# A change to a kernel

A Trainium2 kernel in raw Bass. Each change is traced through the code before it is run; then its result is given, and at the end why.

## The inputs

From the reference program:

~~~python
kernel_name = 'mk_decoder_preln_d1_seqx_r4_662c4c'
~~~

The reference program's inputs, by name, type and shape:

~~~text
x: float32 [8, 512, 512]
ctx_512: float32 [8, 1601, 128]
L0_xattn_Wq: float32 [512, 512]
L0_xattn_Wkv_expand: float32 [1024, 128]
L0_xattn_Wout: float32 [512, 512]
L0_ffn_w_gate: float32 [2048, 512]
L0_ffn_w_up: float32 [2048, 512]
L0_ffn_w_down: float32 [512, 2048]
~~~

## The kernel

This version passes the check below. Parts that the changes do not touch are left out, as marked.

~~~python
from contextlib import ExitStack
import concourse.bass as bass
from concourse import mybir
from concourse.alu_op_type import AluOpType as ALU
F32 = mybir.dt.float32
F32R = mybir.dt.float32r
I32 = mybir.dt.int32
BF16 = mybir.dt.bfloat16
FP8 = mybir.dt.float8e4
ACT = mybir.ActivationFunctionType
AX_X = mybir.AxisListType.X
P = 128
EPS = 1e-5
EXPONENT = 0x7F800000
TINY = 2.0 ** -100
BLOCK = 32
MASKED = -(2.0 ** 126)
ACT_SHIFT = 2.0 ** 4
ACT_MAX = 7.5 * 2.0 ** -6
W_ROUND = 1.5 * 2.0 ** 22
W_MAX = 6.0
INTER_LAG = 3
RING = 4
def psum_plan(T, OC):
    plan = {s: [] for s in ("T", "O", "A", "B", "C0", "C1")}
    for a in range(2):
# ... lines 27 to 40 left out
    for oc in range(OC):
        plan["TO"[oc % 2]] += [("q", oc), ("k", oc), ("outT", oc)]
        for qt in range(T):
# ... lines 44 to 60 left out
def decoder_layer(nc, x, ctx_t, wq_t, wkv_t, wo_t, w_gate, w_up, w_down, out):
    B, N, D = x.shape
    L = ctx_t.shape[1]
    I = w_gate.shape[0]
    T = N // P
    C = D // P
    OC = C
    H = 16
    HD = D // H
    IC = I // P
    HALF = P // 2
    PAIR = 2 * HD
    SCALE = float(HD) ** -0.5
    CH = 512
    WT = w_gate.shape[0] // P
# ... lines 76 to 79 left out
    with es:
        def sb(name, shape, dt=F32):
            return es.enter_context(nc.sbuf_tensor(name, shape, dt))
        def sem(name):
            return es.enter_context(nc.semaphore(name))
# ... lines 85 to 90 left out
        ident = sb("ident", [P, P])
        ident_b = sb("ident_b", [P, P], BF16)
        causal_b = sb("causal_b", [P, P], BF16)
        parity = sb("parity", [P, H])
        minus_half = sb("minus_half", [P, 1])
        x_in = sb("x_in", [P, T, D])
        ctx_in = sb("ctx_in", [P, N])
        ctx_hl = sb("ctx_hl", [P, 2, N], F32R)
        x_res = sb("x_res", [P, T, D])
        xn = sb("xn", [P, T, D])
        out_n = xn
        stats = sb("stats", [P, 3 * T, 6])
        moments = sb("moments", [P, 3 * T, 2])
        var_eps = sb("var_eps", [P, 3 * T])
        rstd = sb("rstd", [P, 3 * T])
        blockdiag = sb("blockdiag", [P, 2, C, 4 * HALF])
        mx1 = sb("mx1", [P, 2, H])
        sum1 = sb("sum1", [P, 2, H])
        rcp1 = sb("rcp1", [P, 2, H])
        nmx2 = sb("nmx2", [P, OC * T, 4])
        sum2 = sb("sum2", [P, OC * T, 4])
        rcp2 = sb("rcp2", [P, OC * T, 4])
        recip_t = sb("recip_t", [P, 2, N])
        recip_x = sb("recip_x", [P, 2, P])
        def phase(*wanted):
            with ExitStack() as room:
                return [room.enter_context(nc.sbuf_tensor(name, shape, dt)) for name, shape, dt in wanted]
        v_own, x_t, s1, p1, pt1, tmp1, o1_t = phase(
            ("v_own", [P, T, D], F32),
            ("x_t", [P, 2, D], F32),
            ("s1", [P, 2, 1024], F32),
            ("p1", [P, 2, 1024], F32),
            ("pt1", [P, 2, 1024], F32),
            ("tmp1", [P, 2, D], F32),
            ("o1_t", [P, 2, D], F32))
        q_st, k_st, p2, q_hl, x_t2, k_hl, pt2, v_sb = phase(
            ("q_st", [3 * HD, 2, 4, N], F32R),
            ("k_st", [3 * HD, 2, 4, N], F32R),
            ("p2", [P, 4, N], F32),
            ("q_hl", [P, 2, N], F32R),
            ("x_t2", [P, 2, C, N], F32R),
            ("k_hl", [P, 2, N], F32R),
            ("pt2", [P, 4, N], F32),
            ("v_sb", [P, T, D], F32))
        inter, scaled, silu, q8, iq, iq_t, xq, xq_t, top, scale6, rscale = phase(
            ("inter", [P, RING, CH], F32),
            ("scaled", [P, RING + 1, CH], F32),
            ("silu", [P, 2, CH], F32),
            ("q8", [P, RING + 2, CH], FP8),
            ("iq", [P, RING, CH], BF16),
            ("iq_t", [P, RING, CH], BF16),
            ("xq", [P, 2, D], BF16),
            ("xq_t", [P, 2, D], BF16),
            ("top", [P, RING + 1, CH // BLOCK], F32),
            ("scale6", [P, RING + 2, CH // BLOCK], F32),
            ("rscale", [P, RING + 1, CH // BLOCK], F32))
        w_raw, w_y, w_pow, w_sum, w_clip, w_q, w_top, w_s, w_r = phase(
            ("w_raw", [P, 2, 3, D], F32), ("w_y", [P, 2, 3, D], F32), ("w_pow", [P, 3, D], F32),
            ("w_sum", [P, 3, D], F32), ("w_clip", [P, 2, 3, D], F32), ("w_q", [P, 2, 3, D], BF16),
            ("w_top", [P, 2, 3 * D // BLOCK], F32), ("w_s", [P, 2, 3 * D // BLOCK], F32),
            ("w_r", [P, 2, 3 * D // BLOCK], F32))
        wq_raw, wkv_raw = phase(("wq_raw", [P, C, D], F32), ("wkv_raw", [P, 2 * D], F32))
        psum = es.enter_context(nc.psum_tensor("psum", [P, 8, 512], F32))
        SLOT = {"T": psum[:, 0:1], "O": psum[:, 1:2], "A": psum[:, 2:4], "B": psum[:, 4:6],
                "C0": psum[:, 6:7], "C1": psum[:, 7:8]}
        filled = {s: sem(f"filled_{s}") for s in SLOT}
        freed = {s: sem(f"freed_{s}") for s in SLOT}
        def where(label):
            return SLOT[slot_of[label][0]]
        def until_free(pe, label):
            s, k = slot_of[label]
            if k:
                pe.wait_ge(freed[s], k)
        def fill_done(ins, label):
            ins.then_inc(filled[slot_of[label][0]], 1)
        def until_filled(eng, label):
            s, k = slot_of[label]
            eng.wait_ge(filled[s], k + 1)
        def until_freed(eng, label):
            s, k = slot_of[label]
            eng.wait_ge(freed[s], k + 1)
        def free(ins, label):
            ins.then_inc(freed[slot_of[label][0]], 1)
        consts_done = sem("consts_done")
        pool_chain = sem("pool_chain")
        s_load = sem("s_load")
        x_loaded, ctx_loaded = sem("x_loaded"), sem("ctx_loaded")
        signals = (
            "var_ready",
            "rstd_ready",
            "dve_chain",
            "ctx_high", "ctx_ready",
            "xn1_ready", "own_ready", "s1_ready", "p1_ready", "rcp1_ready", "x1_ready",
            "xn2_ready", "xt2_high", "xt2_ready",
            "qk_high", "stacked0", "stacked1",
            "nmx_ready", "p2_ready", "values_done", "rx_ready",
            "scale_x", "q8x_ready", "xq_ready",
            "silu_ready", "scales_ready", "scaled_ready", "q8_ready", "iq_ready",
            "out_ready", "stored")
        S = {name: sem(name) for name in signals}
        per_batch = list(S.values()) + list(filled.values()) + list(freed.values()) + [x_loaded, ctx_loaded]
        def next_round():
            nc.all_engine_barrier()
            nc.gpsimd.dma_reset()
            for s in per_batch:
                nc.gpsimd.sem_clear(s)
            nc.all_engine_barrier()
        x_dram = x.rearrange("b (t p e) d -> b e p t d", t=T, e=2)
        out_dram = out.rearrange("b (t p e) d -> b e p t d", t=T, e=2)
        wq_loaded, wkv_loaded, wo_loaded, w_high = (sem(n) for n in ("wq_loaded", "wkv_loaded", "wo_loaded", "w_high"))
        with nc.Block() as block:
            @block.sync
            def _(sp):
                sp.dma_start(wq_raw[:], wq_t.rearrange("(c p) n -> p c n", p=P)).then_inc(wq_loaded, 16)
                sp.dma_start(wkv_raw[:], wkv_t).then_inc(wkv_loaded, 16)
                sp.dma_start(wo_sb[:], wo_t.rearrange("(c p) n -> p c n", p=P)).then_inc(wo_loaded, 16)
                for e in range(2):
                    sp.dma_start(x_in[e * HALF:(e + 1) * HALF], x_dram[0, e]).then_inc(wo_loaded, 16)
                sp.dma_start(ctx_in[:], ctx_t[0]).then_inc(wo_loaded, 16)
                sp.wait_ge(wo_loaded, 64)
            @block.scalar
            def _(act):
                act.wait_ge(wq_loaded, 16)
                act.copy(wq_hl[:, 0], wq_raw[:]).then_inc(w_high, 1)
                act.wait_ge(wkv_loaded, 16)
                act.copy(wkv_hl[:, 0], wkv_raw[:]).then_inc(w_high, 1)
            @block.vector
            def _(dve):
                dve.memset(blockdiag[:], 0.0).then_inc(consts_done, 1)
                dve.wait_ge(w_high, 1)
                dve.tensor_tensor(wq_hl[:, 1], wq_raw[:], wq_hl[:, 0].bitcast(F32), ALU.subtract).then_inc(consts_done, 1)
                dve.wait_ge(w_high, 2)
                dve.tensor_tensor(wkv_hl[:, 1], wkv_raw[:], wkv_hl[:, 0].bitcast(F32),
                                  ALU.subtract).then_inc(consts_done, 1)
            @block.gpsimd
            def _(pool):
                n = [0]
                def link(ins):
                    n[0] += 1
                    ins.then_inc(pool_chain, 1)
                    pool.wait_ge(pool_chain, n[0])
                link(pool.memset(minus_half[:], -0.5))
                for one in (ident, ident_b):
                    link(pool.memset(one[:], 0.0))
                    link(pool.affine_select(out=one[:], in_=one[:], compare_op=ALU.not_equal, fill=1.0,
                                            base=0, pattern=[[-1, P]], channel_multiplier=1))
                link(pool.memset(causal_b[:], 0.0))
                for e in range(2):
                    half = causal_b[e * HALF:(e + 1) * HALF]
                    link(pool.affine_select(out=half, in_=half, compare_op=ALU.is_ge, fill=MASKED, base=e,
                                            pattern=[[-1, P]], channel_multiplier=2))
                link(pool.memset(parity[:], 0.0))
                for e in range(2):
                    link(pool.memset(parity[e * HALF:(e + 1) * HALF, e:H:2], 1.0))
        NB = 3 * D // BLOCK
# ... lines 246 to 251 left out
        def load_weights(eng, k, j):
            eng.dma_start(w_raw[:, j, 0, :], wg_dram[k, j]).then_inc(wl[j], 16)
            eng.dma_start(w_raw[:, j, 1, :], wu_dram[k, j]).then_inc(wl[j], 16)
            eng.dma_start(w_raw[:, j, 2, :].rearrange("p (r c) -> p r c", r=4), wd_dram[k, j]).then_inc(wl[j], 16)
        def flat(ap):
            return ap.rearrange("p a b -> p (a b)")
        def by_block(ap):
            return flat(ap).rearrange("p (n k) -> p n k", k=BLOCK)
        def spread(ap):
            return ap.unsqueeze(2).to_broadcast([P, NB, BLOCK])
        with nc.Fori(0, WT // 2) as k:
            with nc.Block() as block:
                @block.sync
                def _(sp):
                    for j in range(2):
                        load_weights(sp, k, j)
                @block.gpsimd
                def _(pool):
                    for j in range(2):
                        pool.wait_ge(wr_ready, j + 1)
                        pool.tensor_tensor(by_block(w_y[:, j]), by_block(w_raw[:, j]), spread(w_r[:, j]),
                                           ALU.mult).then_inc(wy_ready, 1)
                    for j in range(2):
                        pool.wait_ge(wclip_ready, j + 1)
                        pool.tensor_tensor(by_block(w_q[:, j]), by_block(w_clip[:, j]), spread(w_s[:, j]),
                                           ALU.mult).then_inc(wq_ready, 1)
                @block.vector
                def _(dve):
                    n = [0]
                    def link(ins):
                        n[0] += 1
                        ins.then_inc(w_chain, 1)
                        dve.wait_ge(w_chain, n[0])
                    def scales(j):
                        dve.wait_ge(wl[j], 48)
                        link(dve.tensor_reduce(w_top[:, j], by_block(w_raw[:, j]), AX_X, ALU.max,
                                               apply_absolute_value=True))
                        bits = w_top[:, j].bitcast(I32)
                        link(dve.tensor_scalar(bits, bits, EXPONENT, None, ALU.bitwise_and))
                        link(dve.tensor_scalar(w_s[:, j], w_top[:, j], TINY, 0.25, ALU.max, ALU.mult))
                        dve.reciprocal(w_r[:, j], w_s[:, j]).then_inc(wr_ready, 1)
                    def rounded(j):
                        y = flat(w_y[:, j])
                        dve.wait_ge(wy_ready, j + 1)
                        link(dve.tensor_scalar(flat(w_pow[:]).bitcast(I32), y.bitcast(I32), EXPONENT, None,
                                               ALU.bitwise_and))
                        link(dve.tensor_scalar(flat(w_pow[:]), flat(w_pow[:]), 1.0, W_ROUND, ALU.max, ALU.mult))
                        link(dve.tensor_tensor(flat(w_sum[:]), y, flat(w_pow[:]), ALU.add))
                        link(dve.tensor_tensor(y, flat(w_sum[:]), flat(w_pow[:]), ALU.subtract))
                        dve.tensor_scalar(flat(w_clip[:, j]), y, W_MAX, -W_MAX, ALU.min,
                                          ALU.max).then_inc(wclip_ready, 1)
                    scales(0)
                    scales(1)
                    rounded(0)
                    rounded(1)
                @block.tensor
                def _(pe):
                    for j in range(2):
                        pe.wait_ge(wq_ready, j + 1)
                        for m in range(3):
                            dst = psum[:, 3 * j + m, 0:256].bitcast(BF16)
                            for c in range(4):
                                last = pe.transpose(dst[:, c * P:(c + 1) * P], w_q[:, j, m, c * P:(c + 1) * P],
                                                    ident_b[:])
                            last.then_inc(w_turned, 1)
                @block.scalar
                def _(act):
                    for j in range(2):
                        for m, w in enumerate((wg_sb, wu_sb)):
                            act.wait_ge(w_turned, 3 * j + m + 1)
                            src = psum[:, 3 * j + m, 0:256].bitcast(BF16).rearrange("p (c o) -> p c o", c=4)
                            act.copy(w[:, :, bass.ts(k * 2 + j, P)], src).then_inc(w_stored, 1)
                        act.wait_ge(w_turned, 3 * j + 3)
                        act.copy(wd_sb[:, k * 2 + j, :], psum[:, 3 * j + 2, 0:256].bitcast(BF16)).then_inc(w_stored, 1)
            nc.all_engine_barrier()
            for s in (*wl, w_chain, wy_ready, wr_ready, wclip_ready, wq_ready, w_turned, w_stored):
# ... lines 328 to 331 left out
        def until_values(eng, u):
            oc, qt = units[u]
            if qt == T - 1:
                until_filled(eng, ("outT", oc))
            else:
                eng.wait_ge(S["values_done"], (T - 1) * oc + qt + 1)
        with nc.Fori(0, B) as b:
            with nc.Block() as block:
                @block.sync
                def _(sp):
                    sp.wait_ge(S["x1_ready"], T)
                    for e in range(2):
                        rows = slice(e * HALF, (e + 1) * HALF)
                        sp.dma_start(x_in[rows], x_dram[(b + 1) % B, e]).then_inc(x_loaded, 16)
                    sp.dma_start(ctx_in[:], ctx_t[(b + 1) % B]).then_inc(ctx_loaded, 16)
                    for t in range(T):
                        sp.wait_ge(S["out_ready"], t + 1)
                        for e in range(2):
                            rows = slice(e * HALF, (e + 1) * HALF)
                            sp.dma_start(out_dram[b, e, :, t, :], x_res[rows, t, :]).then_inc(S["stored"], 16)
                    sp.wait_ge(S["stored"], 2 * 16 * T)
                    sp.wait_ge(x_loaded, 32)
                    sp.wait_ge(ctx_loaded, 16)
                @block.gpsimd
                def _(pool):
                    def power(k):
                        pool.wait_ge(S["var_ready"], k + 1)
                        pool.tensor_tensor(rstd[:, k:k + 1], var_eps[:, k:k + 1], minus_half[:],
                                           ALU.pow).then_inc(S["rstd_ready"], 1)
                    def own_values(t):
                        pool.wait_ge(S["xn1_ready"], t + 1)
                        pool.tensor_tensor(v_own[:, t, :].rearrange("p (h d) -> p h d", h=H),
                                           xn[:, t, :].rearrange("p (h d) -> p h d", h=H),
                                           parity[:].unsqueeze(2).to_broadcast([P, H, HD]),
                                           ALU.mult).then_inc(S["own_ready"], 1)
                    def add1(t):
                        until_freed(pool, ("out1T", t))
                        pool.tensor_tensor(x_res[:, t, :], tmp1[:, t % 2, :], x_in[:, t, :],
                                           ALU.add).then_inc(S["x1_ready"], 1)
                    for t in range(T):
                        power(t)
                        own_values(t)
                    for t in range(T):
                        add1(t)
                        power(T + t)
                    for oc in range(OC):
                        if oc >= 2:
                            until_filled(pool, ("scores2", oc - 2, T - 1, 1))
                        for what in "qk":
                            until_freed(pool, (what, oc))
                        for pr in range(2):
                            for hl, st, order in ((q_hl, q_st, (0, 0, 1)), (k_hl, k_st, (0, 1, 0))):
                                for hh in (2 * pr, 2 * pr + 1):
                                    for g, part in enumerate(order):
                                        pool.dma_start(st[g * HD:(g + 1) * HD, oc % 2, hh, :],
                                                       hl[hh * HD:(hh + 1) * HD, part, :]).then_inc(
                                                           S[f"stacked{pr}"], 16)
                    for pr in range(2):
                        pool.wait_ge(S[f"stacked{pr}"], 12 * 16 * OC)
                    def by_scales(dst, src, scales, signal):
                        pool.tensor_tensor(dst.rearrange("p (n k) -> p n k", k=BLOCK),
                                           src.rearrange("p (n k) -> p n k", k=BLOCK),
                                           scales.unsqueeze(2).to_broadcast([P, CH // BLOCK, BLOCK]),
                                           ALU.mult).then_inc(S[signal], 1)
                    def scale_back_x(t):
                        pool.wait_ge(S["q8x_ready"], t + 1)
                        if t >= 2:
                            until_filled(pool, ("xqT", t - 2))
                        by_scales(xq[:, t % 2, :], q8[:, RING + t % 2, :], scale6[:, RING + t % 2, :], "xq_ready")
                    def scale_inter(i):
                        pool.wait_ge(S["scales_ready"], i + 1)
                        if i >= RING:
                            pool.wait_ge(S["q8_ready"], i - RING + 1)
                        by_scales(scaled[:, i % RING, :], inter[:, i % RING, :], rscale[:, i % RING, :],
                                  "scaled_ready")
                    def scale_back(i):
                        pool.wait_ge(S["q8_ready"], i + 1)
                        if i >= RING:
                            until_filled(pool, ("interT", i - RING))
                        by_scales(iq[:, i % RING, :], q8[:, i % RING, :], scale6[:, i % RING, :], "iq_ready")
# ... lines 412 to 423 left out
                def _(dve):
                    n = [0]
                    def link(ins):
                        n[0] += 1
                        ins.then_inc(S["dve_chain"], 1)
                        dve.wait_ge(S["dve_chain"], n[0])
                    def moments_of(src, k):
                        link(dve.bn_stats(stats[:, k, :], src))
                        link(dve.bn_aggr(moments[:, k, :], stats[:, k, :]))
                        dve.tensor_scalar(var_eps[:, k:k + 1], moments[:, k, 1:2], EPS, None,
                                          ALU.add).then_inc(S["var_ready"], 1)
                    def normalise(src, dst, k):
                        dve.wait_ge(S["rstd_ready"], k + 1)
                        return dve.tensor_scalar(dst, src, moments[:, k, 0:1], rstd[:, k:k + 1],
                                                 ALU.subtract, ALU.mult)
# ... lines 439 to 441 left out
                    dve.tensor_tensor(ctx_hl[:, 1, :], ctx_in[:], ctx_hl[:, 0, :].bitcast(F32),
                                      ALU.subtract).then_inc(S["ctx_ready"], 1)
                    for t in range(T):
                        normalise(x_in[:, t, :], xn[:, t, :], t).then_inc(S["xn1_ready"], 1)
                    def shift1(t):
                        sc = where(("scores1", t)).rearrange("p a (h k) -> p (a h) k", k=HALF)
                        until_filled(dve, ("scores1", t))
                        link(dve.tensor_reduce(mx1[:, t % 2, :], sc, AX_X, ALU.max))
                        if t >= 2:
                            dve.wait_ge(S["p1_ready"], t - 1)
                        free(dve.tensor_tensor(s1[:, t % 2, :].rearrange("p (h k) -> p h k", h=H), sc,
                                               mx1[:, t % 2, :].unsqueeze(2).to_broadcast([P, H, HALF]),
                                               ALU.subtract), ("scores1", t))
                    def sums1(t):
                        dve.wait_ge(S["p1_ready"], t + 1)
                        link(dve.tensor_reduce(sum1[:, t % 2, :], p1[:, t % 2, :].rearrange("p (h k) -> p h k", h=H),
                                               AX_X, ALU.add))
                        link(dve.reciprocal(rcp1[:, t % 2, :], sum1[:, t % 2, :]))
                        dve.tensor_tensor(rcp1[:, t % 2, :], rcp1[:, t % 2, :], parity[:],
                                          ALU.mult).then_inc(S["rcp1_ready"], 1)
                    def scale1(t):
                        label = ("out1T", t)
                        until_filled(dve, label)
                        dve.wait_ge(S["rcp1_ready"], t + 1)
                        if t >= 2:
                            dve.wait_ge(S["x1_ready"], t - 1)
                        free(dve.tensor_tensor(tmp1[:, t % 2, :].rearrange("p (h d) -> p h d", h=H),
                                          where(label)[:, 0, :].rearrange("p (h d) -> p h d", h=H),
                                          rcp1[:, t % 2, :].unsqueeze(2).to_broadcast([P, H, HD]),
                                          ALU.mult), label)
                    def low_xt2(t):
                        dve.wait_ge(S["xt2_high"], t + 1)
                        cols = slice(t * P, (t + 1) * P)
                        free(dve.tensor_tensor(x_t2[:, 1, :, cols],
                                               where(("xT2", t))[:, 0, :].rearrange("p (c k) -> p c k", c=C),
                                               x_t2[:, 0, :, cols].bitcast(F32), ALU.subtract), ("xT2", t))
                    def normalise2(t):
                        normalise(x_res[:, t, :], xn[:, t, :], T + t).then_inc(S["xn2_ready"], 1)
                    for s in range(T + 4):
# ... lines 481 to 486 left out
                        if 3 <= s <= T + 2:
                            dve.wait_ge(S["x1_ready"], s - 2)
                            moments_of(x_res[:, s - 3, :], T + s - 3)
                        if 4 <= s:
                            normalise2(s - 4)
                        if 5 <= s:
                            low_xt2(s - 5)
                    low_xt2(T - 1)
                    def low_qk(oc):
                        for j, (what, hl, scale) in enumerate((("q", q_hl, SCALE), ("k", k_hl, 1.0))):
                            dve.wait_ge(S["qk_high"], 2 * oc + j + 1)
                            free(dve.scalar_tensor_tensor(out=hl[:, 1, :], in0=where((what, oc))[:, 0, :],
                                                          scalar=scale, in1=hl[:, 0, :].bitcast(F32),
                                                          op0=ALU.mult, op1=ALU.subtract), (what, oc))
                    def maxima(u):
                        oc, qt = units[u]
                        for pr in range(2):
                            until_filled(dve, ("scores2", oc, qt, pr))
                            dve.tensor_reduce(nmx2[:, u, 2 * pr:2 * pr + 2],
                                              where(("scores2", oc, qt, pr))[:, :, 0:(qt + 1) * P], AX_X, ALU.max,
                                              negate=True).then_inc(S["nmx_ready"], 1)
                    def take_probs(u):
                        oc, qt = units[u]
# ... lines 510 to 516 left out
                    def recips(u):
# ... lines 518 to 523 left out
                        dve.tensor_copy(recip_x[:, u % 2, :].rearrange("p (h d) -> p h d", h=4),
                                        rcp2[:, u, :].unsqueeze(2).to_broadcast([P, 4, HD])).then_inc(S["rx_ready"], 1)
                    def take_out(oc):
                        until_filled(dve, ("outT", oc))
                        until_freed(dve, ("recipT", oc, T - 1))
                        free(dve.tensor_tensor(out_n[:, oc, :], where(("outT", oc))[:, 0, :],
                                               recip_t[:, oc % 2, :], ALU.mult), ("outT", oc))
# ... lines 531 to 548 left out
                    def in_blocks(ap):
                        return ap.rearrange("p (n k) -> p n k", k=BLOCK)
                    def scales_of(src, r, waits=()):
# ... lines 552 to 557 left out
                        link(dve.tensor_scalar(scale6[:, r, :], top[:, r % (RING + 1), :], TINY, ACT_SHIFT, ALU.max,
                                               ALU.mult))
                    def clip(dst, src):
                        return dve.tensor_scalar(dst, src, ACT_MAX, -ACT_MAX, ALU.min, ALU.max, saturate=False)
                    def quantise_x(t):
# ... lines 563 to 586 left out
                    def round_inter(i):
                        dve.wait_ge(S["scaled_ready"], i + 1)
                        clip(q8[:, i % RING, :], scaled[:, i % RING, :]).then_inc(S["q8_ready"], 1)
                    def take_down(t):
                        label = ("down", t)
                        until_filled(dve, label)
                        dve.tensor_tensor(x_res[:, t, :], where(label)[:, 0, :], x_res[:, t, :],
                                          ALU.add).then_inc(S["out_ready"], 1)
                    quantise_x(0)
                    quantise_x(1)
# ... lines 597 to 607 left out
                def _(act):
                    act.copy(ctx_hl[:, 0, :], ctx_in[:]).then_inc(S["ctx_high"], 1)
                    def take_x1(t):
                        label = ("xT1", t)
# ... lines 612 to 614 left out
                        turned = where(label)[:, 0, :].rearrange("p (c k) -> p c k", c=C)
                        act.copy(x_t[:, t % 2, :], where(label)[:, 0, :])
                        for hh in range(4):
                            rows = slice(hh * HD, (hh + 1) * HD)
                            e = hh % 2
                            last = act.copy(blockdiag[rows, t % 2, :, hh * HALF:(hh + 1) * HALF],
                                            turned[rows, :, e * HALF:(e + 1) * HALF])
                        free(last, label)
                    def exp1(t):
                        until_freed(act, ("scores1", t))
                        if t >= 2:
                            until_filled(act, ("probsT1", t - 2, 1))
                            act.wait_ge(S["rcp1_ready"], t - 1)
                        act.activation(p1[:, t % 2, :], s1[:, t % 2, :], ACT.Exp,
                                       scale=SCALE).then_inc(S["p1_ready"], 1)
                    def take_pt1(t):
                        for h in range(2):
                            label = ("probsT1", t, h)
                            until_filled(act, label)
                            if t >= 2:
                                until_filled(act, ("out1", t - 2))
                            free(act.copy(pt1[:, t % 2, h * 512:(h + 1) * 512], where(label)[:, 0, :]), label)
                    def take_o1(t):
                        label = ("out1", t)
                        until_filled(act, label)
                        if t >= 2:
                            until_filled(act, ("out1T", t - 2))
                        free(act.copy(o1_t[:, t % 2, :], where(label)[:, 0, :]), label)
# ... lines 643 to 654 left out
                    for t in range(T):
                        label = ("xT2", t)
                        until_filled(act, label)
                        act.copy(x_t2[:, 0, :, t * P:(t + 1) * P],
                                 where(label)[:, 0, :].rearrange("p (c k) -> p c k", c=C)).then_inc(S["xt2_high"], 1)
                    def high_qk(oc):
                        for what, hl, scale in (("q", q_hl, SCALE), ("k", k_hl, 1.0)):
                            until_filled(act, (what, oc))
                            if oc:
                                for pr in range(2):
                                    act.wait_ge(S[f"stacked{pr}"], 12 * 16 * oc)
                            act.mul(hl[:, 0, :], where((what, oc))[:, 0, :], scale).then_inc(S["qk_high"], 1)
                    def exps(u):
                        oc, qt = units[u]
                        m = (qt + 1) * P
                        for hh in range(4):
                            act.wait_ge(S["nmx_ready"], 2 * u + hh // 2 + 1)
                            if u:
                                until_filled(act, ("probsT2", *units[u - 1], hh))
                            label = ("scores2", oc, qt, hh // 2)
                            ins = act.activation(p2[:, hh, 0:m], where(label)[:, hh % 2, 0:m], ACT.Exp,
                                                 bias=nmx2[:, u, hh:hh + 1], accum_out=sum2[:, u, hh:hh + 1])
                            if hh % 2:
                                free(ins, label)
                            else:
                                ins.then_inc(S["p2_ready"], 1)
                    def take_recip(u):
                        oc, qt = units[u]
                        label = ("recipT", oc, qt)
                        until_filled(act, label)
                        if oc >= 2 and qt == 0:
                            until_freed(act, ("outT", oc - 2))
                        free(act.copy(recip_t[:, oc % 2, qt * P:(qt + 1) * P], where(label)[:, 0, 0:P]), label)
# ... lines 688 to 695 left out
                    def take_xq(t):
                        label = ("xqT", t)
                        until_filled(act, label)
                        if t >= 2:
                            until_filled(act, ("gateup", 4 * (t - 2) + 3))
                        free(act.copy(xq_t[:, t % 2], where(label)[:, 0, 0:256].bitcast(BF16)), label)
                    def silus(i):
                        label = ("gateup", i)
                        until_filled(act, label)
                        if i >= 2:
                            until_freed(act, ("gateup", i - 2))
                        act.activation(silu[:, i % 2, :], where(label)[:, 0, :], ACT.Silu).then_inc(S["silu_ready"], 1)
                    def take_inter(i):
                        label = ("interT", i)
                        until_filled(act, label)
                        free(act.copy(iq_t[:, i % RING, :], where(label)[:, 0, 0:256].bitcast(BF16)), label)
                    for i in range(len(chunks) + INTER_LAG):
                        if i < len(chunks):
                            if i % 4 == 0:
                                take_xq(i // 4)
                            silus(i)
                        if i >= INTER_LAG:
                            take_inter(i - INTER_LAG)
                @block.tensor
                def _(pe):
                    def three(dst, pairs):
                        terms = [(w[i], x[j]) for i, j in ((0, 0), (0, 1), (1, 0)) for w, x in pairs]
                        for n, (w, x) in enumerate(terms):
                            last = pe.matmul(dst, w, x, start=(n == 0), stop=(n == len(terms) - 1))
                        return last
                    def turn_x1(t):
                        label = ("xT1", t)
                        until_free(pe, label)
                        pe.wait_ge(S["xn1_ready"], t + 1)
                        for c in range(C):
                            last = pe.transpose(where(label)[:, 0, c * P:(c + 1) * P],
                                                xn[:, t, c * P:(c + 1) * P], ident[:])
                        fill_done(last, label)
                    def values_of_ctx(a):
                        for j in range(2):
                            cols = slice((2 * a + j) * P, (2 * a + j + 1) * P)
                            last = three(where(("v", a))[:, j, :],
                                         [([ctx_hl[:, i, cols] for i in range(2)],
                                           [wkv_hl[:, i, D:2 * D] for i in range(2)])])
                        fill_done(last, ("v", a))
                    def score1(t):
                        label = ("scores1", t)
                        until_free(pe, label)
                        until_freed(pe, ("xT1", t))
                        for c in range(C):
                            last = pe.matmul(where(label)[:, c // 2, (c % 2) * 256:(c % 2 + 1) * 256],
                                             x_t[:, t % 2, c * P:(c + 1) * P], blockdiag[:, t % 2, c, :],
                                             start=True, stop=True)
                        fill_done(last, label)
                    def turn_p1(t):
                        pe.wait_ge(S["p1_ready"], t + 1)
                        for h in range(2):
                            label = ("probsT1", t, h)
                            until_free(pe, label)
                            for j in range(4):
                                at = h * 512 + j * P
                                last = pe.transpose(where(label)[:, 0, j * P:(j + 1) * P],
                                                    p1[:, t % 2, at:at + P], ident[:])
                            fill_done(last, label)
                    def values1(t):
                        label = ("out1", t)
                        until_free(pe, label)
                        pe.wait_ge(S["own_ready"], t + 1)
                        for j in range(H // 2):
                            if j % 4 == 0:
                                until_freed(pe, ("probsT1", t, j // 4))
                            rows = slice(j % 2 * PAIR, (j % 2 + 1) * PAIR)
                            last = pe.matmul(where(label)[rows, 0, j // 2 * P:(j // 2 + 1) * P],
                                             v_own[:, t, j * PAIR:(j + 1) * PAIR],
                                             pt1[:, t % 2, j * P:(j + 1) * P], start=True, stop=True)
                        fill_done(last, label)
# ... lines 772 to 803 left out
                    def project(oc):
                        cols = slice(oc * P, (oc + 1) * P)
                        until_free(pe, ("q", oc))
                        fill_done(three(where(("q", oc))[:, 0, :],
                                        [([wq_hl[:, i, c, cols] for i in range(2)],
                                          [x_t2[:, i, c, :] for i in range(2)]) for c in range(C)]), ("q", oc))
                        until_free(pe, ("k", oc))
                        fill_done(three(where(("k", oc))[:, 0, :],
                                        [([wkv_hl[:, i, cols] for i in range(2)],
                                          [ctx_hl[:, i, :] for i in range(2)])]), ("k", oc))
                    def score2(u):
                        oc, qt = units[u]
                        m = (qt + 1) * P
                        for pr in range(2):
                            if qt == 0:
                                pe.wait_ge(S[f"stacked{pr}"], 12 * 16 * (oc + 1))
                            label = ("scores2", oc, qt, pr)
                            until_free(pe, label)
                            for j in range(2):
                                hh = 2 * pr + j
                                pe.matmul(where(label)[:, j, 0:m], q_st[:, oc % 2, hh, qt * P:(qt + 1) * P],
                                          k_st[:, oc % 2, hh, 0:m], start=True, stop=False)
                                last = pe.matmul(where(label)[:, j, m - P:m], ident_b[:], causal_b[:],
                                                 start=False, stop=True)
                            fill_done(last, label)
                    def turn_p2(u):
                        oc, qt = units[u]
                        for hh in range(4):
                            label = ("probsT2", oc, qt, hh)
                            until_free(pe, label)
                            if hh % 2:
                                until_freed(pe, ("scores2", oc, qt, hh // 2))
                            else:
                                pe.wait_ge(S["p2_ready"], 2 * u + hh // 2 + 1)
                            for kt in range(qt + 1):
                                last = pe.transpose(where(label)[:, 0, kt * P:(kt + 1) * P],
                                                    p2[:, hh, kt * P:(kt + 1) * P], ident[:])
                            fill_done(last, label)
                    def turn_recip(u):
                        label = ("recipT", *units[u])
                        until_free(pe, label)
                        pe.wait_ge(S["rx_ready"], u + 1)
                        fill_done(pe.transpose(where(label)[:, 0, 0:P], recip_x[:, u % 2, :], ident[:]), label)
# ... lines 847 to 941 left out
def kernel(x, ctx_512, L0_xattn_Wq, L0_xattn_Wkv_expand, L0_xattn_Wout, L0_ffn_w_gate, L0_ffn_w_up, L0_ffn_w_down):
# ... lines 943 to 959 left out
    for name, a in laid.items():
        a = _np.ascontiguousarray(a)
        arrays[f"in_{name}_dram"] = a
        args.append(nc.dram_tensor(f"in_{name}_dram", a.shape, _mybir.dt.from_np(a.dtype), kind="ExternalInput").ap())
    args.append(nc.dram_tensor("out_0_dram", x.shape, _mybir.dt.from_np(_np.dtype("float32")), kind="ExternalOutput").ap())
# ... lines 965 to 968 left out
~~~

## The check

Each version is built for the chip and then run in the instruction-level simulator with its race detector on. The run must end, and the outputs must be finite and agree with the reference within bounds. A version can fail by a data race, a semaphore race, a deadlock, NaN or inf, wrong values, a read of memory that it has not written, or a refusal by the build. The simulator fills memory that was never written with NaN and refuses most reads of bytes that still belong to an earlier tile.

## Change 1, to the kernel above

~~~diff
--- before.py
+++ after.py
@@ -104,6 +104,7 @@
         var_eps = sb("var_eps", [P, 3 * T])
         rstd = sb("rstd", [P, 3 * T])
         blockdiag = sb("blockdiag", [P, 2, C, 4 * HALF])
+        k_bd = sb("k_bd", [P, 2, 2, 4, N], F32R)
         mx1 = sb("mx1", [P, 2, H])
         sum1 = sb("sum1", [P, 2, H])
         rcp1 = sb("rcp1", [P, 2, H])
@@ -115,21 +116,17 @@
         def phase(*wanted):
             with ExitStack() as room:
                 return [room.enter_context(nc.sbuf_tensor(name, shape, dt)) for name, shape, dt in wanted]
-        v_own, x_t, s1, p1, pt1, tmp1, o1_t = phase(
+        v_own, x_t, p1, pt1, tmp1, o1_t = phase(
             ("v_own", [P, T, D], F32),
             ("x_t", [P, 2, D], F32),
-            ("s1", [P, 2, 1024], F32),
-            ("p1", [P, 2, 1024], F32),
+            ("p1", [P, 3, 1024], F32),
             ("pt1", [P, 2, 1024], F32),
             ("tmp1", [P, 2, D], F32),
             ("o1_t", [P, 2, D], F32))
-        q_st, k_st, p2, q_hl, x_t2, k_hl, pt2, v_sb = phase(
-            ("q_st", [3 * HD, 2, 4, N], F32R),
-            ("k_st", [3 * HD, 2, 4, N], F32R),
+        x_t2, q_hl, p2, pt2, v_sb = phase(
+            ("x_t2", [P, 2, C, N], F32R),
+            ("q_hl", [P, 2, 2, N], F32R),
             ("p2", [P, 4, N], F32),
-            ("q_hl", [P, 2, N], F32R),
-            ("x_t2", [P, 2, C, N], F32R),
-            ("k_hl", [P, 2, N], F32R),
             ("pt2", [P, 4, N], F32),
             ("v_sb", [P, T, D], F32))
         inter, scaled, silu, q8, iq, iq_t, xq, xq_t, top, scale6, rscale = phase(
@@ -144,9 +141,9 @@
             ("top", [P, RING + 1, CH // BLOCK], F32),
             ("scale6", [P, RING + 2, CH // BLOCK], F32),
             ("rscale", [P, RING + 1, CH // BLOCK], F32))
-        w_raw, w_y, w_pow, w_sum, w_clip, w_q, w_top, w_s, w_r = phase(
+        w_raw, w_y, w_pow, w_clip, w_q, w_top, w_s, w_r = phase(
             ("w_raw", [P, 2, 3, D], F32), ("w_y", [P, 2, 3, D], F32), ("w_pow", [P, 3, D], F32),
-            ("w_sum", [P, 3, D], F32), ("w_clip", [P, 2, 3, D], F32), ("w_q", [P, 2, 3, D], BF16),
+            ("w_clip", [P, 2, 3, D], F32), ("w_q", [P, 2, 3, D], BF16),
             ("w_top", [P, 2, 3 * D // BLOCK], F32), ("w_s", [P, 2, 3 * D // BLOCK], F32),
             ("w_r", [P, 2, 3 * D // BLOCK], F32))
         wq_raw, wkv_raw = phase(("wq_raw", [P, C, D], F32), ("wkv_raw", [P, 2 * D], F32))
@@ -180,9 +177,9 @@
             "rstd_ready",
             "dve_chain",
             "ctx_high", "ctx_ready",
-            "xn1_ready", "own_ready", "s1_ready", "p1_ready", "rcp1_ready", "x1_ready",
+            "xn1_ready", "own_ready", "p1_ready", "rcp1_ready", "x1_ready",
             "xn2_ready", "xt2_high", "xt2_ready",
-            "qk_high", "stacked0", "stacked1",
+            "qk_high",
             "nmx_ready", "p2_ready", "values_done", "rx_ready",
             "scale_x", "q8x_ready", "xq_ready",
             "silu_ready", "scales_ready", "scaled_ready", "q8_ready", "iq_ready",
@@ -191,7 +188,6 @@
         per_batch = list(S.values()) + list(filled.values()) + list(freed.values()) + [x_loaded, ctx_loaded]
         def next_round():
             nc.all_engine_barrier()
-            nc.gpsimd.dma_reset()
             for s in per_batch:
                 nc.gpsimd.sem_clear(s)
             nc.all_engine_barrier()
@@ -217,6 +213,11 @@
             @block.vector
             def _(dve):
                 dve.memset(blockdiag[:], 0.0).then_inc(consts_done, 1)
+                dve.wait_ge(consts_done, 1)
+                for i in range(2):
+                    for part in range(2):
+                        dve.tensor_copy(k_bd[:, i, part], blockdiag[:].rearrange("p i c k -> p (i c k)").rearrange(
+                            "p (h n) -> p h n", h=4)).then_inc(consts_done, 1)
                 dve.wait_ge(w_high, 1)
                 dve.tensor_tensor(wq_hl[:, 1], wq_raw[:], wq_hl[:, 0].bitcast(F32), ALU.subtract).then_inc(consts_done, 1)
                 dve.wait_ge(w_high, 2)
@@ -296,8 +297,8 @@
                         link(dve.tensor_scalar(flat(w_pow[:]).bitcast(I32), y.bitcast(I32), EXPONENT, None,
                                                ALU.bitwise_and))
                         link(dve.tensor_scalar(flat(w_pow[:]), flat(w_pow[:]), 1.0, W_ROUND, ALU.max, ALU.mult))
-                        link(dve.tensor_tensor(flat(w_sum[:]), y, flat(w_pow[:]), ALU.add))
-                        link(dve.tensor_tensor(y, flat(w_sum[:]), flat(w_pow[:]), ALU.subtract))
+                        link(dve.tensor_tensor(flat(w_clip[:, j]), y, flat(w_pow[:]), ALU.add))
+                        link(dve.tensor_tensor(y, flat(w_clip[:, j]), flat(w_pow[:]), ALU.subtract))
                         dve.tensor_scalar(flat(w_clip[:, j]), y, W_MAX, -W_MAX, ALU.min,
                                           ALU.max).then_inc(wclip_ready, 1)
                     scales(0)
@@ -374,20 +375,6 @@
                     for t in range(T):
                         add1(t)
                         power(T + t)
-                    for oc in range(OC):
-                        if oc >= 2:
-                            until_filled(pool, ("scores2", oc - 2, T - 1, 1))
-                        for what in "qk":
-                            until_freed(pool, (what, oc))
-                        for pr in range(2):
-                            for hl, st, order in ((q_hl, q_st, (0, 0, 1)), (k_hl, k_st, (0, 1, 0))):
-                                for hh in (2 * pr, 2 * pr + 1):
-                                    for g, part in enumerate(order):
-                                        pool.dma_start(st[g * HD:(g + 1) * HD, oc % 2, hh, :],
-                                                       hl[hh * HD:(hh + 1) * HD, part, :]).then_inc(
-                                                           S[f"stacked{pr}"], 16)
-                    for pr in range(2):
-                        pool.wait_ge(S[f"stacked{pr}"], 12 * 16 * OC)
                     def by_scales(dst, src, scales, signal):
                         pool.tensor_tensor(dst.rearrange("p (n k) -> p n k", k=BLOCK),
                                            src.rearrange("p (n k) -> p n k", k=BLOCK),
@@ -447,14 +434,14 @@
                         sc = where(("scores1", t)).rearrange("p a (h k) -> p (a h) k", k=HALF)
                         until_filled(dve, ("scores1", t))
                         link(dve.tensor_reduce(mx1[:, t % 2, :], sc, AX_X, ALU.max))
-                        if t >= 2:
-                            dve.wait_ge(S["p1_ready"], t - 1)
-                        free(dve.tensor_tensor(s1[:, t % 2, :].rearrange("p (h k) -> p h k", h=H), sc,
+                        if t >= 3:
+                            until_filled(dve, ("probsT1", t - 3, 1))
+                        free(dve.tensor_tensor(p1[:, t % 3, :].rearrange("p (h k) -> p h k", h=H), sc,
                                                mx1[:, t % 2, :].unsqueeze(2).to_broadcast([P, H, HALF]),
                                                ALU.subtract), ("scores1", t))
                     def sums1(t):
                         dve.wait_ge(S["p1_ready"], t + 1)
-                        link(dve.tensor_reduce(sum1[:, t % 2, :], p1[:, t % 2, :].rearrange("p (h k) -> p h k", h=H),
+                        link(dve.tensor_reduce(sum1[:, t % 2, :], p1[:, t % 3, :].rearrange("p (h k) -> p h k", h=H),
                                                AX_X, ALU.add))
                         link(dve.reciprocal(rcp1[:, t % 2, :], sum1[:, t % 2, :]))
                         dve.tensor_tensor(rcp1[:, t % 2, :], rcp1[:, t % 2, :], parity[:],
@@ -493,11 +480,18 @@
                             low_xt2(s - 5)
                     low_xt2(T - 1)
                     def low_qk(oc):
-                        for j, (what, hl, scale) in enumerate((("q", q_hl, SCALE), ("k", k_hl, 1.0))):
-                            dve.wait_ge(S["qk_high"], 2 * oc + j + 1)
-                            free(dve.scalar_tensor_tensor(out=hl[:, 1, :], in0=where((what, oc))[:, 0, :],
-                                                          scalar=scale, in1=hl[:, 0, :].bitcast(F32),
-                                                          op0=ALU.mult, op1=ALU.subtract), (what, oc))
+                        dve.wait_ge(S["qk_high"], 2 * oc + 1)
+                        label = ("q", oc)
+                        free(dve.scalar_tensor_tensor(out=q_hl[:, oc % 2, 1, :], in0=where(label)[:, 0, :],
+                                                      scalar=SCALE, in1=q_hl[:, oc % 2, 0, :].bitcast(F32),
+                                                      op0=ALU.mult, op1=ALU.subtract), label)
+                        dve.wait_ge(S["qk_high"], 2 * oc + 2)
+                        label = ("k", oc)
+                        for hh in range(4):
+                            rows = slice(hh * HD, (hh + 1) * HD)
+                            last = dve.tensor_tensor(k_bd[rows, oc % 2, 1, hh, :], where(label)[rows, 0, :],
+                                                     k_bd[rows, oc % 2, 0, hh, :].bitcast(F32), ALU.subtract)
+                        free(last, label)
                     def maxima(u):
                         oc, qt = units[u]
                         for pr in range(2):
@@ -622,10 +616,7 @@
                         free(last, label)
                     def exp1(t):
                         until_freed(act, ("scores1", t))
-                        if t >= 2:
-                            until_filled(act, ("probsT1", t - 2, 1))
-                            act.wait_ge(S["rcp1_ready"], t - 1)
-                        act.activation(p1[:, t % 2, :], s1[:, t % 2, :], ACT.Exp,
+                        act.activation(p1[:, t % 3, :], p1[:, t % 3, :], ACT.Exp,
                                        scale=SCALE).then_inc(S["p1_ready"], 1)
                     def take_pt1(t):
                         for h in range(2):
@@ -658,12 +649,15 @@
                         act.copy(x_t2[:, 0, :, t * P:(t + 1) * P],
                                  where(label)[:, 0, :].rearrange("p (c k) -> p c k", c=C)).then_inc(S["xt2_high"], 1)
                     def high_qk(oc):
-                        for what, hl, scale in (("q", q_hl, SCALE), ("k", k_hl, 1.0)):
-                            until_filled(act, (what, oc))
-                            if oc:
-                                for pr in range(2):
-                                    act.wait_ge(S[f"stacked{pr}"], 12 * 16 * oc)
-                            act.mul(hl[:, 0, :], where((what, oc))[:, 0, :], scale).then_inc(S["qk_high"], 1)
+                        if oc >= 2:
+                            until_filled(act, ("scores2", oc - 2, T - 1, 1))
+                        until_filled(act, ("q", oc))
+                        act.mul(q_hl[:, oc % 2, 0, :], where(("q", oc))[:, 0, :], SCALE).then_inc(S["qk_high"], 1)
+                        until_filled(act, ("k", oc))
+                        for hh in range(4):
+                            rows = slice(hh * HD, (hh + 1) * HD)
+                            last = act.copy(k_bd[rows, oc % 2, 0, hh, :], where(("k", oc))[rows, 0, :])
+                        last.then_inc(S["qk_high"], 1)
                     def exps(u):
                         oc, qt = units[u]
                         m = (qt + 1) * P
@@ -718,10 +712,10 @@
                             take_inter(i - INTER_LAG)
                 @block.tensor
                 def _(pe):
-                    def three(dst, pairs):
+                    def three(dst, pairs, stop=True):
                         terms = [(w[i], x[j]) for i, j in ((0, 0), (0, 1), (1, 0)) for w, x in pairs]
                         for n, (w, x) in enumerate(terms):
-                            last = pe.matmul(dst, w, x, start=(n == 0), stop=(n == len(terms) - 1))
+                            last = pe.matmul(dst, w, x, start=(n == 0), stop=(stop and n == len(terms) - 1))
                         return last
                     def turn_x1(t):
                         label = ("xT1", t)
@@ -755,7 +749,7 @@
                             for j in range(4):
                                 at = h * 512 + j * P
                                 last = pe.transpose(where(label)[:, 0, j * P:(j + 1) * P],
-                                                    p1[:, t % 2, at:at + P], ident[:])
+                                                    p1[:, t % 3, at:at + P], ident[:])
                             fill_done(last, label)
                     def values1(t):
                         label = ("out1", t)
@@ -814,17 +808,16 @@
                     def score2(u):
                         oc, qt = units[u]
                         m = (qt + 1) * P
+                        if qt == 0:
+                            until_freed(pe, ("k", oc))
                         for pr in range(2):
-                            if qt == 0:
-                                pe.wait_ge(S[f"stacked{pr}"], 12 * 16 * (oc + 1))
                             label = ("scores2", oc, qt, pr)
                             until_free(pe, label)
                             for j in range(2):
-                                hh = 2 * pr + j
-                                pe.matmul(where(label)[:, j, 0:m], q_st[:, oc % 2, hh, qt * P:(qt + 1) * P],
-                                          k_st[:, oc % 2, hh, 0:m], start=True, stop=False)
-                                last = pe.matmul(where(label)[:, j, m - P:m], ident_b[:], causal_b[:],
-                                                 start=False, stop=True)
+                                dst = where(label)[:, j, 0:m]
+                                three(dst, [([q_hl[:, oc % 2, i, qt * P:(qt + 1) * P] for i in range(2)],
+                                             [k_bd[:, oc % 2, i, 2 * pr + j, 0:m] for i in range(2)])], stop=False)
+                                last = pe.matmul(dst[:, m - P:m], ident_b[:], causal_b[:], start=False, stop=True)
                             fill_done(last, label)
                     def turn_p2(u):
                         oc, qt = units[u]
~~~

### Trace

1. Hunks in order.
- `k_bd` [P,2,2,4,N] F32R is new and persistent.
- Phase 1 drops `s1` and gives `p1` three slots. Phase 2 drops `q_st`, `k_st`, `k_hl`, doubles `q_hl` and reorders. The weight phase drops `w_sum`.
- Signals `s1_ready`, `stacked0`, `stacked1` go, and so does `dma_reset`.
- Setup DVE zero-fills `k_bd` from `blockdiag`.
- `rounded` uses `w_clip[:, j]` as the sum.
- Pool loses its stacking DMAs and their waits.
- `shift1`, `sums1`, `exp1`, `turn_p1` use `p1[:, t % 3]`.
- `low_qk`, `high_qk` write `q_hl[oc % 2]` and diagonal blocks of `k_bd`.
- `three` gains `stop`; `score2` uses it on 128 partitions.

2. Space. The shapes point to N = D = 512, T = C = OC = 4, HD = 32, HALF = 64. `k_bd` is 16·512·4 = 32768 B. Phases overlay, so the largest counts.
- Before, phase 2: 16384+16384+8192+4096+16384+4096+8192+8192 = 81920.
- After: phase 1 is 8192+4096+12288+8192+4096+4096 = 40960; phase 2 is 16384+8192+8192+8192+8192 = 49152; phase 3 is 38912; the weight phase is 12288+12288+6144+12288+6144+1152 = 50304.
- Net growth is 32768 + 50304 − 81920 = 1152 B.
- The other persistent buffers printed add to about 46756 B. Lines 85 to 90 are left out, but the uses imply `wq_hl` 16384, `wkv_hl` 8192, `wo_sb` 8192 and, if I is 2048, three bf16 weights of 16384.
- That makes 128676 + 32768 + 50304 = 211748 against about 208 KiB (the Trainium skill's SBUF page). It fits by about 1,100 B, subject to those implied shapes.

3. New phase addresses. Phase 1: `v_own` 0–8192, `x_t` –12288, `p1` –24576, `pt1` –32768, `tmp1` –36864, `o1_t` –40960. Phase 2: `x_t2` 0–16384, `q_hl` –24576, `p2` –32768, `pt2` –40960, `v_sb` –49152. Does an early `v_sb` write strike phase 1? It starts at 40960, exactly the end of phase 1, and phase 3 ends at 38912, so neither meets it.

4. `x_t2` formerly lay beyond phase 1 and now covers `v_own`, `x_t` and `p1` slot 0. ACT writes `x_t2[:, 0]` (0–8192, `v_own`). This follows ACT's phase-1 work in order; its driving loop is left out. The `xT2` data needs x1, hence `tmp1`, hence `out1T`, hence `take_o1(t)`, which waits `until_filled(act, ("out1", t))`. For t=3 that means `values1(3)` has read `v_own`. Could xT2(0) be taken before out1(3)? Only if the left-out loop omitted `take_o1(3)`, yet the printed xT2 loop stands after that code. DVE writes `x_t2[:, 1]` (8192–16384) after `xt2_high`. `score1(3)` and `turn_p1(3)` precede `values1(3)` on PE, and `sums1(3)` is DVE's own, its read of `p1` waited for by `link`. Ordered.

5. `q_hl` over p1 slots 1 and 2: ACT writes it after `("q",0)` is filled, and that needs all of `x_t2`, so p1 is dead. `p2` over `pt1` and `pt2` over `tmp1`, `o1_t` are later still.

6. Phase 3 now covers `x_t2`, `q_hl`, `p2` and much of `pt2`. Its first writer is the quantiser, whose input needs the output projection over every oc. `take_out(3)` waits `until_filled(dve, ("outT", oc))`, so the last `pt2` reads on PE are finished. The quantiser body is partly left out; the data dependence still holds. Across batches `next_round` has two barriers.

7. `p1` rotation. t=0,1,2 write slots 0,1,2 with no earlier user. t=3 returns to slot 0: DVE waits `probsT1(0,1)` filled, which means PE has transposed both halves and exp1(0) is done. The other reader, `sums1(0)`, is earlier on DVE and its read is waited for by `link`. `exp1` waits `until_freed(scores1,t)`, so the in-place read follows the subtraction. `sums1` and `turn_p1` wait `p1_ready` t+1. Is a cycle possible, with DVE waiting on `turn_p1(0)` at shift1(3)? That transpose needs p1_ready 1. No later DVE action is visible in that chain; the PE loop is left out.

8. `k_bd` initialisation. `blockdiag` has 2·4·256 = 2048 elements = 4·512, so the view fits. `wait_ge(consts_done, 1)` can be met only by the memset, since the later increments follow it. Four copies cover every (i, part) pair, outputs being F32R. Off-diagonal rows are never written again, so they stay zero. The setup Block ends before use.

9. `rounded`: add writes `w_clip[:, j]`, linked; subtract reads it into y, linked; the final clip overwrites it from y and only then raises `wclip_ready`. Pool reads after j+1. For j=1 a different half is used, and iterations are separated by a barrier.

10. `high_qk`/`low_qk`. oc=0: ACT writes q high, qk_high 1; DVE subtracts and frees q, which lets PE fill k in the same bank. ACT copies four 32-row blocks, and the last raises qk_high to 2. The ACT queue is strict FIFO by the Trainium skill's PSUM page, so the increment covers all four. DVE then reads four blocks and frees k. Partition starts are 0, 32, 64, 96; `tensor_tensor` has one PSUM and one SBUF input in the same quadrant. ACT and DVE never share the bank at once.

11. Slot reuse. At oc=2 ACT waits `("scores2", 0, 3, 1)` filled, the last PE reader of slot 0; oc=3 likewise waits for oc=1. DVE's low writes follow `qk_high`, so they inherit that wait. Can ACT block ahead of an exps that PE needs? The call placement is left out; the wait matches the one Pool had for the stacks, one oc stricter than ACT's former wait through `stacked`. Nothing printed closes a cycle, so a small doubt remains.

12. `score2`. At qt=0 PE waits `until_freed(pe, ("k", oc))`; q was freed earlier in the same slot, so both low parts and, through qk_high 2oc+2, both high parts have landed. The products are hi·hi, hi·lo, lo·hi, the same three as the old 96-row stack. The 128-row contraction meets zeros outside head hh. start holds on the first only; the mask matmul adds on m−P:m with stop. For qt=0, m=128; for qt=3, m=512, one bank. Correct values.

13. Removed Pool block. Its waits guarded only the stacks; Pool's next work waits `var_ready`, `q8x_ready` and so on. `dma_reset` served Pool-queue DMAs and no printed one remains in the loop. SP waits for its own `stored`, `x_loaded`, `ctx_loaded` before the barrier, so the clears are safe.

14. Weighing. No fault is found. The tight space and the left-out call order are the remaining risks. The riskiest new access is `x_t2` over live phase-1 buffers, closed by `until_filled(act, ("out1", t))` ahead of the xT2 copies. The forecast is that the version passes.

Verdict before the run: it passes the check (chance of passing: 85 in 100).

### Result

The version passed the check.

## Why change 1 passed

A near version read memory that it had not written, or went out of bounds:

~~~text
RuntimeError: Attempt to read data for sbuf tensor v_sb (id: 48) accessed memory that's potentially conflicting with
  - o1_t (line 118, 
~~~

From that version to this one (the hunks that bear on the fault; 4 others are left out):

~~~diff
--- before.py
+++ after.py
@@ -117,18 +117,16 @@
             with ExitStack() as room:
                 return [room.enter_context(nc.sbuf_tensor(name, shape, dt)) for name, shape, dt in wanted]
-        v_own, x_t, s1, p1, pt1, tmp1, o1_t = phase(
+        v_own, x_t, p1, pt1, tmp1, o1_t = phase(
             ("v_own", [P, T, D], F32),
             ("x_t", [P, 2, D], F32),
-            ("s1", [P, 2, 1024], F32),
-            ("p1", [P, 2, 1024], F32),
+            ("p1", [P, 3, 1024], F32),
             ("pt1", [P, 2, 1024], F32),
             ("tmp1", [P, 2, D], F32),
             ("o1_t", [P, 2, D], F32))
-        x_t2, q_hl, p2, pt2, _, v_sb = phase(
+        x_t2, q_hl, p2, pt2, v_sb = phase(
             ("x_t2", [P, 2, C, N], F32R),
             ("q_hl", [P, 2, 2, N], F32R),
             ("p2", [P, 4, N], F32),
             ("pt2", [P, 4, N], F32),
-            ("under_phase1", [P, N], F32),
             ("v_sb", [P, T, D], F32))
         inter, scaled, silu, q8, iq, iq_t, xq, xq_t, top, scale6, rscale = phase(
~~~

The easiest place to break is `v_sb`, which this version moves down to the edge of phase 1. The `phase` helper leaves its `ExitStack` before the next call, so each phase starts again at the same base and nothing but timing and offsets separates the buffers.

With `s1` gone and `p1` at three slots, phase 1 takes 8192+4096+12288+8192+4096+4096 = 40960 bytes per partition, and `o1_t` ends there. `x_t2`, `q_hl`, `p2` and `pt2` take 16384+3·8192 = 40960, so `v_sb` starts exactly where `o1_t` ends.

In the near version `s1` (8192) and a two-slot `p1` (8192) put `o1_t` at 40960–45056. The 2048-byte `under_phase1` moved `v_sb` only to 43008–51200, so 43008–45056 belonged to both. The message names that pair: a read of `v_sb` conflicting with `o1_t`. Likely `v_sb` is filled from the context values before or during the first attention, and `act.copy(o1_t...)` then takes the shared bytes; the fill is in left-out lines.

The deciding rule comes from the code and the message: a buffer filled while another phase is live may share no byte with a buffer that this phase still uses. In the kernel before the change `v_sb` began at 73728, beyond the 45056 bytes of phase 1.

The trace in hindsight. The forecast was right. Step 3 decided it: `v_sb` "starts at 40960, exactly the end of phase 1", which recounts correctly and is the edge that the near version crossed. The recounts give 46756 persistent bytes printed, 38912 for phase 3, 50304 for the weight phase and a growth of 1152.

Step 2's total of 211748 rests on inferred shapes in left-out lines. Steps 4, 7 and 11 rest partly on left-out loops. The pass settles their doubts about space and deadlock for the build and the simulator; a chip run is not run. Step 14 ranked `x_t2` as riskiest, while the near failure was at `v_sb`.

To carry over. When phases overlay the same SBUF and a buffer of a later phase is filled while an earlier phase is live, add up both layouts in bytes and check that it overlaps no buffer that the earlier phase still uses.
